# A change to a kernel

A Trainium2 kernel in Tile for eight cores. Each change is traced through the code before it is run; then its result is given, and at the end why.

## The inputs

From the reference program:

~~~python
kernel_name = 'mk_macaron_d1_jaxref_r4_a3cb0b'
~~~

The reference program's inputs, by name, type and shape, before any split over the cores:

~~~text
L0_attn_x: bfloat16 [2, 2048, 256]
L0_attn_Wq: bfloat16 [256, 256]
L0_attn_bq: bfloat16 [256]
L0_attn_Wk: bfloat16 [256, 1024]
L0_attn_bk: bfloat16 [1024]
L0_attn_Wv: bfloat16 [256, 1024]
L0_attn_bv: bfloat16 [1024]
L0_attn_Wo: bfloat16 [1024, 256]
L0_attn_bo: bfloat16 [256]
L0_attn_Wc: bfloat16 [16, 64]
L0_ffn_W_r: bfloat16 [256, 256]
L0_ffn_W_k: bfloat16 [256, 256]
L0_ffn_W_v: bfloat16 [256, 256]
L0_ffn_mu_r: bfloat16 [256]
L0_ffn_mu_k: bfloat16 [256]
~~~

## The kernel

This version passes the check below.

~~~python
import numpy as np
from concourse import bass, mybir
bf16 = mybir.dt.bfloat16
f32 = mybir.dt.float32
AF = mybir.ActivationFunctionType
OP = mybir.AluOpType
ALL = ("core_a", "core_b", "hbm")
G8 = [list(range(8))]
EPS = 1e-5
def input_shard_spec():
    return {
        "L0_attn_x": ("core_a", None, None),
        "L0_attn_Wq": (None, ALL),
        "L0_attn_bq": (ALL,),
        "L0_attn_Wk": (None, ALL),
        "L0_attn_bk": (ALL,),
        "L0_attn_Wv": (None, ALL),
    }
def _select_table():
    t = np.zeros((8, 32, 8), np.float32)
    for c in range(8):
        b, r = divmod(c, 4)
        for i in range(4):
            k = 4 * i + r - 1
            if k >= 0:
                t[c, k, i] = 1.0
                t[c, 8 * (k // 4) + 4 * b + k % 4, 4 + i] = 1.0
    return t
def kernel(tc, ins, outs):
    nc = tc.nc
    x = ins["L0_attn_x"]
    W = {k: ins["L0_ffn_W_" + k] for k in "rkv"}
    table = nc.inline_tensor(_select_table(), name="halo_select")
    from contextlib import ExitStack
    with ExitStack() as es:
        cst = es.enter_context(tc.sbuf_pool(name="cst", bufs=1))
        sm = es.enter_context(tc.sbuf_pool(name="sm", bufs=8))
        wk = es.enter_context(tc.sbuf_pool(name="wk", bufs=4))
        pp = es.enter_context(tc.sbuf_pool(name="pp", bufs=4))
        ps_o = es.enter_context(tc.psum_pool(name="ps_o", bufs=2))
        es_x = es.enter_context(ExitStack())
        ps_x = es_x.enter_context(tc.psum_pool(name="ps_x", bufs=5))
        es.enter_context(tc.manual_schedule())
        def const(shape, dt, name):
            return cst.tile(shape, dt, name=name)
        wld = {k: const([128, 2, 256], bf16, "wld_" + k) for k in "rkv"}
        xb = const([128, 4, 256], bf16, "xb")
        xh = const([16, 256], bf16, "xh")
        sel32 = const([32, 8], f32, "sel32")
        mu = const([128, 2, 2], bf16, "mu")
        wq = const([128, 2, 32], bf16, "wq")
        wc = const([32, 128], bf16, "wc")
        bq = const([32, 1], bf16, "bq")
        bk = const([128, 1], bf16, "bk")
        wkk = const([128, 2, 128], bf16, "wkk")
        wv = const([128, 2, 128], bf16, "wv")
        wo = const([128, 8, 256], bf16, "wo")
        bv = const([128, 8], bf16, "bv")
        bo = const([128, 256], bf16, "bo")
        xa = [const([128, 8, 256], bf16, f"xa{i}") for i in range(4)]
        yr = [const([128, 8, 128], bf16, f"yr{i}") for i in range(4)]
        og = [const([128, 8, 256], bf16, f"og{i}") for i in range(4)]
        hal = const([32, 256], bf16, "hal")
        V = [[const([128, 4, 2, 65], bf16, f"v{b}{i}") for i in range(4)] for b in range(2)]
        ident = const([128, 128], bf16, "ident")
        mhalf = const([128, 4], f32, "mhalf")
        dummy = const([128, 1], f32, "dummy")
        wz = const([128, 512], bf16, "wz")
        nc.vector.memset(wz[:], 0.0)
        nc.vector.memset(ident[:], 1.0)
        nc.vector.memset(mhalf[:], -0.5)
        nc.scalar.dma_start(out=mu[:, 1, :], in_=ins["L0_ffn_mu_k"].rearrange("(a p) -> p a", p=128))
        nc.scalar.dma_start(out=wld["k"][:], in_=W["k"].rearrange("(a p) c -> p a c", p=128))
        nc.scalar.dma_start(out=xh[:], in_=x[0].rearrange("(k p) f -> k p f", p=128)[:, 127, :])
        pid = nc.sync.partition_id()
        rr = nc.sync.snap(pid % 4) if hasattr(nc.sync, "snap") else pid % 4
        xv = x[0].rearrange("(i q p) f -> q p i f", i=4, q=4, p=128)
        nc.sync.dma_start(out=xb[:, 0, :], in_=xv[bass.ds(rr, 1), :, 0, :].rearrange("o p f -> (o p) f"))
        nc.sync.dma_start(out=sel32[:], in_=table[bass.ds(pid, 1), :, :].rearrange("o p f -> (o p) f"))
        nc.scalar.dma_start(out=mu[:, 0, :], in_=ins["L0_ffn_mu_r"].rearrange("(a p) -> p a", p=128))
        nc.scalar.dma_start(out=wld["r"][:], in_=W["r"].rearrange("(a p) c -> p a c", p=128))
        nc.scalar.dma_start(out=wld["v"][:], in_=W["v"].rearrange("(a p) c -> p a c", p=128))
        nc.sync.dma_start(out=xb[:, 1:4, :], in_=xv[bass.ds(rr, 1), :, 1:4, :].rearrange("o p i f -> (o p) i f"))
        warm_t = ps_x.tile([128, 512], f32, tag="warm", bufs=1, name="warm")
        def warm(n, cols=512):
            for _ in range(n):
                nc.tensor.matmul(warm_t[:, 0:cols], lhsT=wz[:, 0:128], rhs=wz[:, 0:cols], start=True, stop=True,
                                 skip_group_check=True)
        warm(8)
        nc.gpsimd.affine_select(out=ident[:], in_=ident[:], pattern=[[-1, 128]], compare_op=OP.is_equal,
                                fill=0.0, base=0, channel_multiplier=1)
        nc.gpsimd.memset(wc[:], 0.0)
        nc.scalar.activation(dummy[:], mhalf[:, 0:1], AF.Exp)
        nc.sync.dma_start(out=wq[:], in_=ins["L0_attn_Wq"].rearrange("(a p) c -> p a c", p=128))
        nc.sync.dma_start(out=wc[0:16, 0:64], in_=ins["L0_attn_Wc"][:, :])
        nc.sync.dma_start(out=wc[16:32, 64:128], in_=ins["L0_attn_Wc"][:, :])
        nc.sync.dma_start(out=bq[:], in_=ins["L0_attn_bq"].rearrange("(p o) -> p o", o=1))
        nc.sync.dma_start(out=bk[:], in_=ins["L0_attn_bk"].rearrange("(p o) -> p o", o=1))
        nc.sync.dma_start(out=wkk[:], in_=ins["L0_attn_Wk"].rearrange("(a p) c -> p a c", p=128))
        nc.sync.dma_start(out=wv[:], in_=ins["L0_attn_Wv"].rearrange("(a p) c -> p a c", p=128))
        nc.sync.dma_start(out=wo[:], in_=ins["L0_attn_Wo"].rearrange("(a p) c -> p a c", p=128))
        nc.sync.dma_start(out=bv[:], in_=ins["L0_attn_bv"].rearrange("(a p) -> p a", p=128))
        nc.sync.dma_start(out=bo[:], in_=ins["L0_attn_bo"][:].partition_broadcast(128))
        cc = es.enter_context(tc.collective(
            replica_groups=G8, sems=16,
            shared_outs=[t[:] for t in xa + yr + og] + [hal[:]]))
        sems = list(cc.sems)
        def bcast(dst, src, **kw):
            s = sems.pop(0)
            inc = cc.remote_dma_broadcast_einops(dst, src, remote_sem=s, **kw)
            cc.wait_inc(s, inc, acquire=[dst])
        x_open = [True]
        early = [True]
        def psum(shape, dt, name):
            if x_open[0]:
                return ps_x.tile(shape, dt, tag="x", name=name)
            return ps_o.tile(shape, dt, tag="o", name=name)
        def copy_out(dst, src):
            if early[0]:
                nc.scalar.copy(dst, src)
            else:
                nc.vector.tensor_copy(dst, src)
        def ln_stats(src, n):
            st = sm.tile([n, 6], f32, name="st", tag="st")
            nc.vector.bn_stats(st[:], src)
            mv = sm.tile([n, 2], f32, name="mv", tag="mv")
            nc.vector.bn_aggr(mv[:], st[:])
            ve = sm.tile([n, 1], f32, name="ve", tag="ve")
            nc.vector.tensor_scalar(ve[:], mv[:, 1:2], EPS, None, op0=OP.add)
            rs = sm.tile([n, 1], f32, name="rs", tag="rs")
            if early[0]:
                nc.gpsimd.tensor_tensor(rs[:], ve[:], mhalf[:n, 0:1], op=OP.pow)
            return mv, rs, ve
        def ln_pow(st, n):
            if not early[0]:
                nc.gpsimd.tensor_tensor(st[1][:], st[2][:], mhalf[:n, 0:1], op=OP.pow)
        def ln_apply(src, dst, st):
            nc.vector.tensor_scalar(dst, src, st[0][:, 0:1], st[1][:], op0=OP.subtract, op1=OP.mult)
        def transposed(src):
            pt = psum([128, 2, 128], bf16, "ptx")
            for ct in range(2):
                nc.tensor.transpose(pt[:, ct, :], src[:, ct * 128:(ct + 1) * 128], ident[:])
            return pt
        wT = {}
        def ffn(xt, resid, out, halo=None):
            pk = psum([128, 2, 128], f32, "pk")
            for s in range(2):
                if s == 1 and halo is not None:
                    halo()
                for jt in range(2):
                    for ct in range(2):
                        nc.tensor.matmul(pk[:, jt, :], lhsT=wT["k"][s][:, ct, jt * 128:(jt + 1) * 128],
                                         rhs=xt[:, ct, 1 - s:129 - s], start=(s == 0 and jt == 0 and ct == 0),
                                         stop=(s == 1 and ct == 1), skip_group_check=True)
            rk = wk.tile([128, 2, 128], bf16, name="rk", tag="rk")
            if early[0]:
                nc.scalar.activation(rk[:], pk[:], AF.Relu)
            else:
                nc.vector.tensor_scalar(rk[:], pk[:], 0.0, None, op0=OP.max)
            pr = psum([128, 256], f32, "pr")
            n = 0
            for s in range(2):
                for ct in range(2):
                    nc.tensor.matmul(pr[:], lhsT=xt[:, ct, 1 - s:129 - s], rhs=wT["r"][s][:, ct, :],
                                     start=(n == 0), stop=(n == 3))
                    n += 1
            if early[0]:
                yield 0.8
            k2 = wk.tile([128, 2, 128], bf16, name="k2", tag="k2")
            nc.vector.tensor_tensor(k2[:], rk[:], rk[:], op=OP.mult)
            th = wk.tile([128, 256], f32, name="th", tag="th")
            nc.scalar.activation(th[:], pr[:], AF.Tanh, scale=0.5)
            if not early[0]:
                yield 0.8
            pv = psum([128, 256], f32, "pv")
            for jt in range(2):
                nc.tensor.matmul(pv[:], lhsT=k2[:, jt, :], rhs=wT["v"][:, jt, :], start=(jt == 0), stop=(jt == 1))
            if early[0]:
                yield 0.3
            u = wk.tile([128, 256], f32, name="u", tag="u")
            nc.vector.scalar_tensor_tensor(u[:], th[:], 1.0, pv[:], op0=OP.add, op1=OP.mult)
            nc.vector.tensor_tensor(out, u[:], resid, op=OP.add)
        xnh = const([16, 256], bf16, "xnh")
        xt1 = [const([128, 2, 129], bf16, f"xt1_{i}") for i in range(4)]
        x1 = [const([128, 256], f32, f"x1_{i}") for i in range(4)]
        phs = const([128, 2, 4], bf16, "phs")
        def stage1(i):
            st = ln_stats(xb[:, i, :], 128)
            yield 0
            assert early[0]
            xn = wk.tile([128, 256], bf16, name="xn", tag="xn")
            ln_apply(xb[:, i, :], xn[:], st)
            pt = transposed(xn)
            if early[0]:
                yield 0.1
            copy_out(xt1[i][:, :, 1:129], pt[:])
            nc.gpsimd.tensor_copy(xt1[i][:, :, 0:1], phs[:, :, i:i + 1])
            yield 0
            yield from ffn(xt1[i], xb[:, i, :], x1[i][:])
            st = ln_stats(x1[i][:], 128)
            yield 0
            if not early[0]:
                ln_pow(st, 128)
                yield 0
            xn2 = wk.tile([128, 256], bf16, name="xn2", tag="xn")
            ln_apply(x1[i][:], xn2[:], st)
            pt = transposed(xn2)
            if early[0]:
                yield 0.1
            xs = wk.tile([128, 2, 128], bf16, name="xs", tag="xs")
            copy_out(xs[:], pt[:])
            if not early[0]:
                yield 0
            bcast(xa[i][:], xs[:].rearrange("p a t -> p (a t)"), repeat="R p f -> S p R f")
        sel = const([32, 8], bf16, "sel")
        muf = const([128, 2, 2], f32, "muf")
        omu = const([128, 2, 2], f32, "omu")
        wT["v"] = const([128, 2, 256], bf16, "wvT")
        for k in "kr":
            wT[k] = (const([128, 2, 256], bf16, f"w{k}T1"), const([128, 2, 256], bf16, f"w{k}T2"))
        def weight_t(k):
            pt = ps_x.tile([128, 2, 256], bf16, tag="x", name="pt")
            for ct in range(2):
                for dt_ in range(2):
                    nc.tensor.transpose(pt[:, ct, dt_ * 128:(dt_ + 1) * 128],
                                        wld[k][:, dt_, ct * 128:(ct + 1) * 128], ident[:])
            return pt
        s1 = [stage1(i) for i in range(4)]
        sth = ln_stats(xh[:], 16)
        nc.vector.tensor_copy(muf[:, 1, :], mu[:, 1, :])
        nc.vector.tensor_scalar(omu[:, 1, :], mu[:, 1, :], -1.0, 1.0, op0=OP.mult, op1=OP.add)
        ptk = weight_t("k")
        for s, m_ in ((0, muf), (1, omu)):
            for ct in range(2):
                nc.scalar.activation(wT["k"][s][:, ct, :], ptk[:, ct, :], AF.Copy, scale=m_[:, 1, ct:ct + 1])
        warm(1)
        next(s1[0])
        ln_apply(xh[:], xnh[:], sth)
        nc.vector.tensor_copy(sel[:], sel32[:])
        nc.vector.tensor_copy(muf[:, 0, :], mu[:, 0, :])
        nc.vector.tensor_scalar(omu[:, 0, :], mu[:, 0, :], -1.0, 1.0, op0=OP.mult, op1=OP.add)
        ptr = weight_t("r")
        for ct in range(2):
            nc.scalar.activation(wT["r"][1][:, ct, :], ptr[:, ct, :], AF.Copy, scale=omu[:, 0, ct:ct + 1])
        ph = ps_x.tile([128, 2, 4], f32, tag="x", name="ph")
        for ct in range(2):
            nc.tensor.matmul(ph[:, ct, :], lhsT=xnh[:, ct * 128:(ct + 1) * 128], rhs=sel[0:16, 0:4],
                             start=True, stop=True)
        next(s1[0])
        nc.vector.tensor_copy(phs[:], ph[:])
        ptv = weight_t("v")
        next(s1[0])
        warm(2, 256)
        nc.vector.tensor_tensor(wT["r"][0][:], ptr[:], muf[:, 0, :].unsqueeze(2).to_broadcast([128, 2, 256]), op=OP.mult)
        nc.scalar.mul(wT["v"][:], ptv[:], 0.25)
        next(s1[1])
        next(s1[0])
        next(s1[0])
        next(s1[1])
        next(s1[1])
        wqT = const([32, 2, 128], bf16, "wqT")
        wqc = const([128, 2, 128], bf16, "wqc")
        bqc = const([128, 1], f32, "bqc")
        bkf = const([128, 1], f32, "bkf")
        bvb = const([128, 8, 128], bf16, "bvb")
        bias_o = const([128, 256], f32, "bias_o")
        x1b = [const([128, 256], f32, f"x1b_{i}") for i in range(4)]
        def prep_q():
            pq = psum([32, 2, 128], bf16, "pq")
            for ct in range(2):
                nc.tensor.transpose(pq[:, ct, :], wq[:, ct, :], ident[:])
            nc.scalar.copy(wqT[:], pq[:])
            yield
            pw = psum([128, 2, 128], f32, "pw")
            for ct in range(2):
                nc.tensor.matmul(pw[:, ct, :], lhsT=wqT[:, ct, :], rhs=wc[:], start=True, stop=True)
            nc.scalar.copy(wqc[:], pw[:])
            pb = psum([128, 1], f32, "pb")
            nc.tensor.matmul(pb[:], lhsT=wc[:], rhs=bq[:], start=True, stop=True)
            nc.scalar.copy(bqc[:], pb[:])
            nc.scalar.copy(bkf[:], bk[:])
        def prep_bias():
            nc.gpsimd.tensor_copy(bvb[:], bv[:].unsqueeze(2).to_broadcast([128, 8, 128]))
            yield 0
            yield 0
            pbo = psum([128, 256], f32, "pbo")
            for kt in range(8):
                nc.tensor.matmul(pbo[:], lhsT=bvb[:, kt, :], rhs=wo[:, kt, :], start=(kt == 0), stop=(kt == 7))
            nc.vector.tensor_tensor(bias_o[:], pbo[:], bo[:], op=OP.add)
            yield 1.0
        qT = [[const([128, 512], bf16, f"qT{b}{i}") for i in range(4)] for b in range(2)]
        kT = [[const([128, 512], bf16, f"kT{b}{i}") for i in range(4)] for b in range(2)]
        Y = [const([128, 8, 128], bf16, f"Y{i}") for i in range(4)]
        rec = const([128, 2, 8, 4], f32, "rec")
        def project(b, i):
            xv_ = xa[i][:].rearrange("p r (a t) -> p a r t", a=2)
            for w_, bias_, dst in ((wqc, bqc, qT[b][i]), (wkk, bkf, kT[b][i])):
                p_ = psum([128, 512], f32, "pqk")
                for ct in range(2):
                    nc.tensor.matmul(p_[:], lhsT=w_[:, ct, :], rhs=xv_[:, ct, 4 * b:4 * b + 4, :],
                                     start=(ct == 0), stop=(ct == 1))
                if early[0] and w_ is wkk:
                    nc.scalar.activation(dst[:], p_[:], AF.Identity, bias=bias_[:])
                else:
                    nc.vector.tensor_scalar(dst[:], p_[:], bias_[:], None, op0=OP.add)
            yield 1.06
            p_ = psum([128, 4, 128], f32, "pvv")
            for q in range(4):
                for ct in range(2):
                    nc.tensor.matmul(p_[:, q, :], lhsT=xv_[:, ct, 4 * b + q, :], rhs=wv[:, ct, :],
                                     start=(ct == 0), stop=(ct == 1))
            nc.vector.tensor_copy(V[b][i][:, :, :, 0:64], p_[:].rearrange("p q (h l) -> p q h l", h=2))
            yield 0.53
        def finalize(i):
            tail = i == 3
            nc.gpsimd.tensor_tensor(x1b[i][:], x1[i][:], bias_o[:], op=OP.add)
            yield 0
            pt = psum([128, 8, 128], bf16, "pty")
            for kt in range(8):
                nc.tensor.transpose(pt[:, kt, :], yr[i][:, kt, :], ident[:])
            yT = wk.tile([128, 8, 128], bf16, name="yT", tag="yT")
            nc.vector.tensor_copy(yT[:], pt[:])
            yield 0.55
            po = psum([128, 256], f32, "po")
            for kt in range(8):
                nc.tensor.matmul(po[:], lhsT=yT[:, kt, :], rhs=wo[:, kt, :], start=(kt == 0), stop=(kt == 7))
            x2 = wk.tile([128, 256], f32, name="x2", tag="x2")
            nc.vector.tensor_tensor(x2[:], po[:], x1b[i][:], op=OP.add)
            st = ln_stats(x2[:], 128)
            yield 1.05
            ln_pow(st, 128)
            yield 0
            xn3 = wk.tile([128, 256], bf16, name="xn3", tag="xn3")
            ln_apply(x2[:], xn3[:], st)
            pt = transposed(xn3)
            xt = wk.tile([128, 2, 129], bf16, name="xt3", tag="xt3")
            copy_out(xt[:, :, 1:129], pt[:])
            yield 0.1
            bcast(hal[8 * i:8 * i + 8, :], xn3[127:128, :], repeat="R p f -> S (R p) f")
            yield 0
            yield 0
            def halo():
                ph = psum([128, 2, 1], f32, "ph3")
                n = 8 * (i + 1)
                for ct in range(2):
                    nc.tensor.matmul(ph[:, ct, :], lhsT=hal[0:n, ct * 128:(ct + 1) * 128],
                                     rhs=sel[0:n, 4 + i:5 + i], start=True, stop=True)
                nc.vector.tensor_copy(xt[:, :, 0:1], ph[:])
            ob = wk.tile([128, 256], bf16, name="ob", tag="ob")
            if not tail:
                halo()
                yield 0.05
            yield from ffn(xt, x2[:], ob[:], halo=halo if tail else None)
            yield 0
            bcast(og[i][:], ob[:], repeat="R p f -> S p R f")
            for b in range(2):
                nc.sync.dma_start(out=outs[0][b, 512 * i:512 * i + 512, :].rearrange("(r p) f -> p r f", p=128),
                                  in_=og[i][:, 4 * b:4 * b + 4, :])
        steps = [(b, g, p) for g in range(8) for b in range(2) for p in range(g + 1)]
        S_t, P_t, acc_t = {}, {}, {}
        def qk(t):
            b, g, p = steps[t]
            S = S_t[t] = ps_s.tile([128, 2, 512], f32, tag="S", name="S")
            for kt in range(2):
                d = 128 if (p == g and kt == 1) else 0
                ki, kq = divmod(2 * p + kt, 4)
                for h in range(2):
                    hs = slice(64 * h, 64 * h + 64)
                    nc.tensor.matmul(S[:, h, 256 * kt:256 * kt + 256 - d],
                                     lhsT=kT[b][ki][hs, kq * 128:(kq + 1) * 128],
                                     rhs=qT[b][g // 2][hs, 256 * (g % 2) + d:256 * (g % 2) + 256],
                                     start=True, stop=True)
        def softexp(t):
            b, g, p = steps[t]
            S = S_t.pop(t)
            P = P_t[t] = pp.tile([128, 2, 512], bf16, tag="P", name="P")
            n = 384 if p == g else 512
            nc.scalar.activation(P[:, :, 0:n], S[:, :, 0:n], AF.Exp, scale=0.125)
            if p == g:
                for kt in range(2):
                    nc.gpsimd.affine_select(out=P[:, :, 256 * kt:256 * kt + 128], in_=P[:, :, 256 * kt:256 * kt + 128],
                                            pattern=[[0, 2], [1, 128]], compare_op=OP.is_ge, fill=0.0,
                                            base=0, channel_multiplier=-1)
        def av(t):
            b, g, p = steps[t]
            P = P_t.pop(t)
            if p == 0:
                acc_t[(b, g)] = [ps_a.tile([128, 2, 2, 65], f32, tag=f"acc{z}", name=f"acc{z}") for z in range(2)]
            acc = acc_t[(b, g)]
            for kt in range(2):
                ki, kq = divmod(2 * p + kt, 4)
                for h in range(2):
                    for qb in range(2):
                        if p == g and kt == 1 and qb == 0:
                            continue
                        col = 256 * kt + 128 * qb - (128 if p == g and kt == 1 else 0)
                        for z in range(2):
                            zs = slice(64 * z, 64 * z + 64)
                            nc.tensor.matmul(acc[z][:, h, qb, :], lhsT=P[zs, h, col:col + 128],
                                             rhs=V[b][ki][zs, kq, h, :],
                                             start=(p == 0 and kt == 0 and h == 0 and qb == 0),
                                             stop=(p == g and kt == qb), skip_group_check=True)
            if p == g:
                lo = wk.tile([128, 2, 2, 65], f32, name="lo", tag="lo")
                nc.vector.tensor_copy(lo[:], acc[0][:])
                u = wk.tile([128, 2, 2, 65], f32, name="su", tag="su")
                nc.vector.tensor_tensor(u[:], lo[:], acc[1][:], op=OP.add)
                rc = rec[:, b, g, :].rearrange("p (h q) -> p h q", h=2)
                nc.vector.reciprocal(rc, u[:, :, :, 64])
                i = g // 2
                s0 = 4 * b + 2 * (g % 2)
                nc.vector.tensor_tensor(
                    Y[i][:, s0:s0 + 2, :].rearrange("p q (h l) -> p h q l", h=2), u[:, :, :, 0:64],
                    rc.unsqueeze(3).to_broadcast([128, 2, 2, 64]), op=OP.mult)
        def hop(task):
            for c in task:
                return c
            return None
        def drain(task):
            for _ in task:
                pass
        pq_ = prep_q()
        hop(s1[0])
        hop(s1[1])
        hop(s1[2])
        hop(pq_)
        hop(s1[0])
        warm(2, 256)
        hop(s1[0])
        hop(s1[1])
        hop(s1[2])
        hop(s1[1])
        hop(s1[2])
        drain(pq_)
        hop(s1[3])
        hop(s1[2])
        hop(s1[1])
        hop(s1[1])
        hop(s1[2])
        hop(s1[3])
        hop(s1[3])
        proj = {(b, i): project(b, i) for i in range(4) for b in range(2)}
        hop(proj[(0, 0)])
        hop(s1[2])
        for b in range(2):
            for i in range(4):
                nc.gpsimd.memset(V[b][i][:, :, :, 64:65], 1.0)
        es_x.close()
        x_open[0] = False
        ps_s = es.enter_context(tc.psum_pool(name="ps_s", bufs=2))
        ps_a = es.enter_context(tc.psum_pool(name="ps_a", bufs=1))
        qk(0)
        hop(proj[(0, 0)])
        hop(proj[(1, 0)])
        hop(s1[2])
        early[0] = False
        bias_task = prep_bias()
        active = [proj[(1, 0)], s1[2]]
        waiting = [proj[(0, 1)], s1[3], proj[(1, 1)], bias_task, proj[(0, 2)], proj[(1, 2)], proj[(0, 3)], proj[(1, 3)]]
        start_at = {}
        sends = {}
        credit = 0.0
        turn = 0
        def run_background(credit):
            nonlocal turn
            done = set()
            while credit > 0:
                while len(active) < 2 and waiting:
                    active.append(waiting.pop(0))
                cand = [a_ for a_ in active if id(a_) not in done]
                if not cand:
                    break
                task = cand[turn % len(cand)]
                c = hop(task)
                if c is None:
                    active.remove(task)
                else:
                    done.add(id(task))
                    credit -= c
                    turn += 1
            return credit
        for t in range(len(steps)):
            b, g, p = steps[t]
            if t + 1 < len(steps):
                b1, g1, p1 = steps[t + 1]
                if p1 == 0 and g1 % 2 == 0:
                    drain(s1[g1 // 2])
                    drain(proj[(b1, g1 // 2)])
                qk(t + 1)
            softexp(t)
            for i in sends.pop(t, ()):
                bcast(yr[i][:], Y[i][:], rearrange="R p S f -> S p R f")
            if t in start_at:
                drain(bias_task)
                waiting.append(start_at.pop(t))
            credit = min(credit + (0.45 if p < g else 0.35), 1.0)
            late = t >= 1 and steps[t - 1][2] == 0
            if late:
                credit = run_background(credit)
            if t >= 1:
                av(t - 1)
                bb, gg, p_ = steps[t - 1]
                if bb == 1 and gg % 2 == 1 and p_ == gg and gg < 7:
                    sends[t + 2] = [gg // 2]
                    start_at[t + 4] = finalize(gg // 2)
            if not late:
                credit = run_background(credit)
        av(len(steps) - 1)
        for task in active + waiting:
            drain(task)
        bcast(yr[3][:], Y[3][:], rearrange="R p S f -> S p R f")
        early_tail = True
        drain(finalize(3))
~~~

## The check

Each version is built for the chip and then run in the instruction-level simulator with its race detector on. The run must end, and the outputs must be finite and agree with the reference within bounds. A version can fail by a data race, a semaphore race, a deadlock, NaN or inf, wrong values, a read of memory that it has not written, or a refusal by the build. The simulator fills memory that was never written with NaN and refuses most reads of bytes that still belong to an earlier tile. Tile gives a tile its slot at its first write; tiles of one tag take their slots in the order in which the code first writes them, while other ready work may be reordered; a deadlock over slots is found when the kernel is built.

## Change 1, to the kernel above

~~~diff
--- before.py
+++ after.py
@@ -17,7 +17,7 @@
         "L0_attn_Wv": (None, ALL),
     }
 def _select_table():
-    t = np.zeros((8, 32, 8), np.float32)
+    t = np.zeros((8, 32, 24), np.float32)
     for c in range(8):
         b, r = divmod(c, 4)
         for i in range(4):
@@ -25,6 +25,7 @@
             if k >= 0:
                 t[c, k, i] = 1.0
                 t[c, 8 * (k // 4) + 4 * b + k % 4, 4 + i] = 1.0
+                t[c, 4 * b + k % 4, 8 + 4 * (k // 4) + i] = 1.0
     return t
 def kernel(tc, ins, outs):
     nc = tc.nc
@@ -35,18 +36,19 @@
     with ExitStack() as es:
         cst = es.enter_context(tc.sbuf_pool(name="cst", bufs=1))
         sm = es.enter_context(tc.sbuf_pool(name="sm", bufs=8))
-        wk = es.enter_context(tc.sbuf_pool(name="wk", bufs=4))
+        wk = es.enter_context(tc.sbuf_pool(name="wk", bufs=3))
         pp = es.enter_context(tc.sbuf_pool(name="pp", bufs=4))
-        ps_o = es.enter_context(tc.psum_pool(name="ps_o", bufs=2))
-        es_x = es.enter_context(ExitStack())
+        es_p = es.enter_context(ExitStack())
+        es_p.enter_context(tc.manual_schedule())
+        ps_o = es_p.enter_context(tc.psum_pool(name="ps_o", bufs=2))
+        es_x = es_p.enter_context(ExitStack())
         ps_x = es_x.enter_context(tc.psum_pool(name="ps_x", bufs=5))
-        es.enter_context(tc.manual_schedule())
         def const(shape, dt, name):
             return cst.tile(shape, dt, name=name)
         wld = {k: const([128, 2, 256], bf16, "wld_" + k) for k in "rkv"}
         xb = const([128, 4, 256], bf16, "xb")
         xh = const([16, 256], bf16, "xh")
-        sel32 = const([32, 8], f32, "sel32")
+        sel32 = const([32, 24], f32, "sel32")
         mu = const([128, 2, 2], bf16, "mu")
         wq = const([128, 2, 32], bf16, "wq")
         wc = const([32, 128], bf16, "wc")
@@ -61,6 +63,13 @@
         yr = [const([128, 8, 128], bf16, f"yr{i}") for i in range(4)]
         og = [const([128, 8, 256], bf16, f"og{i}") for i in range(4)]
         hal = const([32, 256], bf16, "hal")
+        fl = const([1, 16], f32, "fl")
+        fr = const([1, 8, 16], f32, "fr")
+        bad = const([1, 1], mybir.dt.int32, "bad")
+        ones = const([128, 1], bf16, "ones")
+        Ys = const([128, 8, 4, 128], bf16, "Ys")
+        yrs = const([128, 8, 4, 128], bf16, "yrs")
+        hals = const([8, 1024], bf16, "hals")
         V = [[const([128, 4, 2, 65], bf16, f"v{b}{i}") for i in range(4)] for b in range(2)]
         ident = const([128, 128], bf16, "ident")
         mhalf = const([128, 4], f32, "mhalf")
@@ -90,6 +99,8 @@
         nc.gpsimd.affine_select(out=ident[:], in_=ident[:], pattern=[[-1, 128]], compare_op=OP.is_equal,
                                 fill=0.0, base=0, channel_multiplier=1)
         nc.gpsimd.memset(wc[:], 0.0)
+        nc.gpsimd.memset(fl[:], 0.0)
+        nc.gpsimd.memset(ones[:], 1.0)
         nc.scalar.activation(dummy[:], mhalf[:, 0:1], AF.Exp)
         nc.sync.dma_start(out=wq[:], in_=ins["L0_attn_Wq"].rearrange("(a p) c -> p a c", p=128))
         nc.sync.dma_start(out=wc[0:16, 0:64], in_=ins["L0_attn_Wc"][:, :])
@@ -102,8 +113,8 @@
         nc.sync.dma_start(out=bv[:], in_=ins["L0_attn_bv"].rearrange("(a p) -> p a", p=128))
         nc.sync.dma_start(out=bo[:], in_=ins["L0_attn_bo"][:].partition_broadcast(128))
         cc = es.enter_context(tc.collective(
-            replica_groups=G8, sems=16,
-            shared_outs=[t[:] for t in xa + yr + og] + [hal[:]]))
+            replica_groups=G8, sems=20,
+            shared_outs=[t[:] for t in xa + yr + og] + [hal[:], fr[:], yrs[:], hals[:]]))
         sems = list(cc.sems)
         def bcast(dst, src, **kw):
             s = sems.pop(0)
@@ -212,7 +223,7 @@
             if not early[0]:
                 yield 0
             bcast(xa[i][:], xs[:].rearrange("p a t -> p (a t)"), repeat="R p f -> S p R f")
-        sel = const([32, 8], bf16, "sel")
+        sel = const([32, 24], bf16, "sel")
         muf = const([128, 2, 2], f32, "muf")
         omu = const([128, 2, 2], f32, "omu")
         wT["v"] = const([128, 2, 256], bf16, "wvT")
@@ -419,6 +430,26 @@
         def drain(task):
             for _ in task:
                 pass
+        def guard_flag():
+            good = wk.tile([128, 64], f32, name="good", tag="good")
+            recf = rec[:].rearrange("p b g q -> p (b g q)")
+            nc.vector.tensor_scalar(good[:], recf, 1e-15, None, op0=OP.is_ge)
+            nc.vector.scalar_tensor_tensor(good[:], recf, 1e15, good[:], op0=OP.is_le, op1=OP.mult)
+            cnt = sm.tile([128, 1], f32, name="cnt", tag="cnt")
+            nc.vector.tensor_reduce(cnt[:], good[:], axis=mybir.AxisListType.X, op=OP.add)
+            cntb = sm.tile([128, 1], bf16, name="cntb", tag="cntb")
+            nc.vector.tensor_copy(cntb[:], cnt[:])
+            yield 0
+            pc = psum([1, 1], f32, "pc")
+            nc.tensor.matmul(pc[:], lhsT=cntb[:], rhs=ones[:], start=True, stop=True)
+            nc.vector.tensor_copy(fl[:, 0:1], pc[:])
+            yield 0
+            bcast(fr[:], fl[:], repeat="R p f -> S p R f")
+            yield 0
+        def guard_load():
+            tot = sm.tile([1, 1], f32, name="tot", tag="tot")
+            nc.vector.tensor_reduce(tot[:], fr[:, :, 0], axis=mybir.AxisListType.X, op=OP.add)
+            nc.vector.tensor_scalar(bad[:], tot[:], 8 * 128 * 64 - 0.5, None, op0=OP.is_lt)
         pq_ = prep_q()
         hop(s1[0])
         hop(s1[1])
@@ -447,8 +478,8 @@
                 nc.gpsimd.memset(V[b][i][:, :, :, 64:65], 1.0)
         es_x.close()
         x_open[0] = False
-        ps_s = es.enter_context(tc.psum_pool(name="ps_s", bufs=2))
-        ps_a = es.enter_context(tc.psum_pool(name="ps_a", bufs=1))
+        ps_s = es_p.enter_context(tc.psum_pool(name="ps_s", bufs=2))
+        ps_a = es_p.enter_context(tc.psum_pool(name="ps_a", bufs=1))
         qk(0)
         hop(proj[(0, 0)])
         hop(proj[(1, 0)])
@@ -509,5 +540,102 @@
         for task in active + waiting:
             drain(task)
         bcast(yr[3][:], Y[3][:], rearrange="R p S f -> S p R f")
-        early_tail = True
-        drain(finalize(3))
+        fin = finalize(3)
+        gf = guard_flag()
+        hop(fin)
+        drain(gf)
+        hop(fin)
+        hop(fin)
+        hop(fin)
+        hop(fin)
+        hop(fin)
+        guard_load()
+        drain(fin)
+        es_p.close()
+        flag = nc.values_load(bad[0:1, 0:1], min_val=0, max_val=1)
+        with tc.If(flag == 1, preferred_fallthrough_block=False):
+            with ExitStack() as ex:
+                ex.enter_context(tc.manual_schedule())
+                early[0] = True
+                x_open[0] = True
+                ps_big = ex.enter_context(tc.psum_pool(name="ps_big", bufs=1))
+                ps_x = ex.enter_context(tc.psum_pool(name="ps_r", bufs=3))
+                rb = ex.enter_context(tc.sbuf_pool(name="rb", bufs=1))
+                r1 = ex.enter_context(tc.sbuf_pool(name="r1", bufs=1))
+                for b in range(2):
+                    for j in range(16):
+                        n = 128 * (j + 1)
+                        qi, qq = divmod(j, 4)
+                        for h in range(2):
+                            hs = slice(64 * h, 64 * h + 64)
+                            Sp = ps_big.tile([128, 2048], f32, tag="big", name="Sp")
+                            for k0 in range(0, n, 512):
+                                kn = min(512, n - k0)
+                                nc.tensor.matmul(Sp[:, k0:k0 + kn], lhsT=qT[b][qi][hs, qq * 128:qq * 128 + 128],
+                                                 rhs=kT[b][k0 // 512][hs, 0:kn], start=True, stop=True)
+                            Ss = rb.tile([128, 2048], f32, tag="Ss", name="Ss")
+                            for k0 in range(0, n, 512):
+                                kn = min(512, n - k0)
+                                nc.vector.tensor_scalar(Ss[:, k0:k0 + kn], Sp[:, k0:k0 + kn], 0.125, None, op0=OP.mult)
+                            nc.gpsimd.affine_select(out=Ss[:, n - 128:n], in_=Ss[:, n - 128:n], pattern=[[-1, 128]],
+                                                    compare_op=OP.is_ge, fill=-3e38, base=0, channel_multiplier=1)
+                            nm = sm.tile([128, 1], f32, name="nm", tag="nm")
+                            nc.vector.tensor_reduce(nm[:], Ss[:, 0:n], axis=mybir.AxisListType.X, op=OP.max)
+                            nc.vector.tensor_scalar(nm[:], nm[:], -1.0, None, op0=OP.mult)
+                            Pq = rb.tile([128, 2048], bf16, tag="Pq", name="Pq")
+                            l_ = sm.tile([128, 1], f32, name="l_", tag="l_")
+                            nc.scalar.activation(Pq[:, 0:n], Ss[:, 0:n], AF.Exp, bias=nm[:], accum_out=l_[:])
+                            rl = sm.tile([128, 1], f32, name="rl", tag="rl")
+                            nc.vector.reciprocal(rl[:], l_[:])
+                            PT = rb.tile([128, 16, 128], bf16, tag="PT", name="PT")
+                            for k0 in range(0, j + 1, 8):
+                                m = min(8, j + 1 - k0)
+                                pt = ps_x.tile([128, 8, 128], bf16, tag="x", name="ptp")
+                                for k in range(m):
+                                    nc.tensor.transpose(pt[:, k, :], Pq[:, (k0 + k) * 128:(k0 + k + 1) * 128], ident[:])
+                                nc.vector.tensor_copy(PT[:, k0:k0 + m, :], pt[:, 0:m, :])
+                            pa = ps_x.tile([128, 64], f32, tag="x", name="pa")
+                            for k in range(j + 1):
+                                nc.tensor.matmul(pa[:], lhsT=PT[:, k, :], rhs=V[b][k // 4][:, k % 4, h, 0:64],
+                                                 start=(k == 0), stop=(k == j))
+                            nc.vector.tensor_scalar(Ys[:, 4 * b + qq, qi, 64 * h:64 * h + 64], pa[:], rl[:], None, op0=OP.mult)
+                bcast(yrs[:].rearrange("p r i f -> p r (i f)"), Ys[:].rearrange("p r i f -> p r (i f)"),
+                      rearrange="R p S f -> S p R f")
+                og2 = r1.tile([128, 4, 256], bf16, name="og2_", tag="og2_")
+                xn4 = r1.tile([128, 4, 256], bf16, name="xn4", tag="xn4")
+                x2s = r1.tile([128, 4, 256], f32, name="x2s", tag="x2s")
+                xts = r1.tile([128, 4, 2, 129], bf16, name="xts", tag="xts")
+                for i in range(4):
+                    pt = ps_x.tile([128, 8, 128], bf16, tag="x", name="pty2")
+                    for kt in range(8):
+                        nc.tensor.transpose(pt[:, kt, :], yrs[:, kt, i, :], ident[:])
+                    yT = wk.tile([128, 8, 128], bf16, name="yT", tag="yT")
+                    nc.vector.tensor_copy(yT[:], pt[:])
+                    po = ps_x.tile([128, 256], f32, tag="x", name="po2")
+                    for kt in range(8):
+                        nc.tensor.matmul(po[:], lhsT=yT[:, kt, :], rhs=wo[:, kt, :], start=(kt == 0), stop=(kt == 7))
+                    nc.vector.tensor_tensor(x2s[:, i, :], po[:], x1b[i][:], op=OP.add)
+                    st = ln_stats(x2s[:, i, :], 128)
+                    ln_apply(x2s[:, i, :], xn4[:, i, :], st)
+                    pt = ps_x.tile([128, 2, 128], bf16, tag="x", name="ptx2")
+                    for ct in range(2):
+                        nc.tensor.transpose(pt[:, ct, :], xn4[:, i, ct * 128:(ct + 1) * 128], ident[:])
+                    nc.vector.tensor_copy(xts[:, i, :, 1:129], pt[:])
+                bcast(hals[:], xn4[127:128, :, :].rearrange("p i f -> p (i f)"), repeat="R p f -> S (R p) f")
+                for i in range(4):
+                    ph = ps_x.tile([128, 2, 1], f32, tag="x", name="ph4")
+                    for ct in range(2):
+                        for q in range(i + 1):
+                            nc.tensor.matmul(ph[:, ct, :], lhsT=hals[:, q * 256 + ct * 128:q * 256 + (ct + 1) * 128],
+                                             rhs=sel[0:8, 8 + 4 * q + i:9 + 4 * q + i], start=(q == 0), stop=(q == i))
+                    nc.vector.tensor_copy(xts[:, i, :, 0:1], ph[:])
+                    for _ in ffn(xts[:, i], x2s[:, i, :], og2[:, i, :]):
+                        pass
+                s_og = sems.pop(0)
+                inc = sum(cc.remote_dma_broadcast_einops(xa[i][:], og2[:, i, :], remote_sem=s_og,
+                                                         repeat="R p f -> S p R f") for i in range(4))
+                cc.wait_inc(s_og, inc, acquire=[xa[i][:] for i in range(4)])
+                for b in range(2):
+                    for i in range(4):
+                        nc.sync.dma_start(out=outs[0][b, 512 * i:512 * i + 512, :].rearrange("(r p) f -> p r f", p=128),
+                                          in_=xa[i][:, 4 * b:4 * b + 4, :])
~~~

### Trace

**Step 1. The hunks in order.**
- `_select_table` widens from 8 to 24 columns and adds one entry at row `4*b + k%4`, column `8 + 4*(k//4) + i`.
- `wk` goes from 4 to 3 buffers. `es_p` now owns `manual_schedule`, `ps_o`, `es_x`, and later `ps_s` and `ps_a`.
- `sel32` and `sel` become `[32, 24]`.
- New constants: `fl`, `fr`, `bad`, `ones`, `Ys`, `yrs`, `hals`. Two gpsimd memsets fill `fl` and `ones`.
- The collective takes 20 semaphores and three more shared outputs.
- `guard_flag` and `guard_load` are added and interleaved with `finalize(3)`.
- `es_p.close()`, `values_load`, then a `tc.If` holding a safe softmax and a second output write. `early_tail` disappears; nothing read it.

**Step 2. Table indices.** The largest k is 4*3+3-1 = 14, so the largest new column is 8+4*3+3 = 23, below 24. The old uses `sel[0:16, 0:4]` and `sel[0:n, 4+i:5+i]` read columns 0 to 7, whose entries are unchanged. The DMA `table[bass.ds(pid, 1), :, :]` now carries `[32, 24]` into `[32, 24]`, and `tensor_copy(sel[:], sel32[:])` matches.

**Step 3. Does `wk` with three slots deadlock in written order?** A deadlock needs a fourth tile of a tag written before the first one's last reader is written.
- `rk` spans the early `yield 0.8`. The hops run s1[0] fourth then fifth; s1[1] fourth only after s1[0]'s fifth; s1[2] fourth after s1[1]'s fifth. At most one is live.
- `th` spans `yield 0.3`: s1[0] reaches its sixth hop before s1[1]'s fifth, and s1[1]'s sixth precedes s1[2]'s fifth. On these early hops one is live.
- `xn` is written and transposed in one hop. Late `xs` spans one `yield 0`.
- `x2`, `xt3`, `ob` and `yT` belong to `finalize`. `while len(active) < 2` admits at most two tasks, and the final drain runs them one after another. Two live, three slots.
- `lo`, `su` and `good` have no reader outside their own hop or call.

Three slots are enough on this order.

**Step 4. SBUF bytes per partition.** Constants come to about 126,790: `xa` and `og` 16,384 each, `yr`, `Y`, `qT`, `kT`, `Ys`, `yrs` 8,192 each, `V` 8,320, the rest smaller. `wk` is about 11,104 * 3 = 33,312, `pp` 8,192, `sm` about 2,560. Inside the branch `rb` is 8,192+4,096+4,096 = 16,384 and `r1` about 10,272. The sum is about 197,510. The Trainium skill's SBUF page gives roughly 208 KiB usable, 212,992, so about 15 KB remains, and 32-byte padding of the small tiles costs a few hundred.

**Step 5. PSUM.** `es_p.close()` releases `ps_a`, `ps_s` and `ps_o`. `ps_big` holds 2048 fp32, four banks; `ps_r` has three slots of at most 2 KiB (`[128, 8, 128]` bf16). That is seven of eight banks. Does `psum()` reach the new pool? `ps_x` is a variable of `kernel`, rebound before use, and `x_open[0] = True`, so the closure sees it. `ffn` takes `pk`, `pr`, `pv`: three tiles, and the pool has three slots.

**Step 6. Semaphores.** The old 16 go to xa, yr, hal and og, four each. New pops: `fr`, `yrs`, `hals`, `s_og`. That makes 20, so `sems.pop(0)` never meets an empty list.

**Step 7. The guard value.** At `guard_flag`, `av(len(steps) - 1)` has been written, so all 2*8*4 = 64 columns of `rec` have a writer. `good` is 1 or 0; `cnt` is fp32 and reaches 64, exact in `cntb` bf16. The matmul has 128 rows, M=1, N=1, and yields 8192. `fl` was wholly zeroed by gpsimd, then column 0 is overwritten by VectorE, so the 16 sent values are all defined. `fr[:, :, 0]` has eight values, total 65536. The comparison is against 65535.5 with `is_lt`: 65536 gives 0. The values are exact in fp32, so with ordinary softmax denominators the branch is not taken, and every core computes the same flag.

**Step 8. The guard's order and operands.** The hops of `fin`: first writes `x1b`, then `gf` drains, then five hops reach the yield after the `hal` broadcast. `guard_load` reads `fr`, whose acquire came in `bcast(fr[:], fl[:], ...)`. Does the extra broadcast make a cycle among cores? Each core sends yr[3], fr, hal, og in the same order, and the `fl` inputs need only local work, so no core waits on a later send of another. `pc` uses the two-slot `ps_o` tag and is copied at once. VectorE reads only one PSUM input in that copy.

**Step 9. The flag load.** `bad` is int32, written by `tensor_scalar` before `values_load`, and Tile orders the read. `manual_schedule` has been left by then; `cc` is still open. Whether the builder minds leaving it while the collective stays open is not in the printed lines.

**Step 10. The branch must build even if skipped.** The Q·K operands are `[64, 128]` and `[64, kn]` from the same 64 partitions; each matmul covers at most 512 columns in one bank. `affine_select` runs on SBUF `Ss`, not PSUM. `activation` with a `[128,1]` bias and an fp32 `accum_out` is legal. Each of `Ss`, `Pq`, `PT` is read only over its written columns. For j=0, n=128 and one block; j=7, n=1024, eight blocks in one pass; j=15, n=2048, two passes of eight. `hals` `[8, 1024]` fits `[1, 1024]` from eight ranks, and `sel[0:8, ...]` matches its eight rows. `ffn(xts[:, i], ...)` indexes an AP of `[128, 2, 129]`.

**Step 11. Results if it were entered.** `Ys[:, 4*b + qq, qi, ...]` places block 4*qi+qq as `Y` did, and `yrs[:, kt, i, :]` is read as `yr[i][:, kt, :]` was. `s_og` waits for the sum of four increments, so partial arrivals do not pass. The second write of `outs[0]` follows the first under Tile's dependencies.

**Step 12. Weighing.** No certain fault was found. The riskiest new access is the reading of `fr` and then `bad` into the branch; `cc.wait_inc(s, inc, acquire=[dst])` closes the first, and the 65536 against 65535.5 comparison keeps the normal path. The remaining doubt is a builder refusal of remote DMA, waits or a nested manual schedule inside `tc.If`, on which the printed lines say nothing. The forecast is a pass.

Verdict before the run: it passes the check (chance of passing: 69 in 100).

### Result

The version passed the check.

## Why change 1 passed

A near version deadlocked:

~~~text
concourse.bass_interp.DeadlockException: Deadlock detected!
Tile yr2_148 (needed by I-201, InstRemoteDMABroadcastHostgenTriggerAnt from kernel.py::115) is waiting for a slot of tag 'yr2' (without tag= or offset=, a tile's tag is its name) of pool 'cst' (bufs=1); all of that tag's slots are held by yr2_136.
If the tiles on a line above must be live at the same time, raise bufs= for their tag or give some of them another tag.
Core 0, ins I-202, InstRegisterAlu from kernel.py::115 deadlocked waiting for instruction I-201, InstRemoteDMABroadcastHostgenTriggerAnt from kernel.py::115 to start in instruction I-202
[cut]
~~~

From that version to this one (the hunks that bear on the fault; one other is left out):

~~~diff
--- before.py
+++ after.py
@@ -68,7 +68,7 @@
         bad = const([1, 1], mybir.dt.int32, "bad")
         ones = const([128, 1], bf16, "ones")
-        Y2 = const([128, 8, 4, 128], bf16, "Y2")
-        yr2 = const([128, 8, 4, 128], bf16, "yr2")
-        hal2 = const([8, 1024], bf16, "hal2")
+        Ys = const([128, 8, 4, 128], bf16, "Ys")
+        yrs = const([128, 8, 4, 128], bf16, "yrs")
+        hals = const([8, 1024], bf16, "hals")
         V = [[const([128, 4, 2, 65], bf16, f"v{b}{i}") for i in range(4)] for b in range(2)]
         ident = const([128, 128], bf16, "ident")
@@ -115,5 +115,5 @@
         cc = es.enter_context(tc.collective(
             replica_groups=G8, sems=20,
-            shared_outs=[t[:] for t in xa + yr + og] + [hal[:], fr[:], yr2[:], hal2[:]]))
+            shared_outs=[t[:] for t in xa + yr + og] + [hal[:], fr[:], yrs[:], hals[:]]))
         sems = list(cc.sems)
         def bcast(dst, src, **kw):
@@ -599,6 +599,6 @@
                                 nc.tensor.matmul(pa[:], lhsT=PT[:, k, :], rhs=V[b][k // 4][:, k % 4, h, 0:64],
                                                  start=(k == 0), stop=(k == j))
-                            nc.vector.tensor_scalar(Y2[:, 4 * b + qq, qi, 64 * h:64 * h + 64], pa[:], rl[:], None, op0=OP.mult)
-                bcast(yr2[:].rearrange("p r i f -> p r (i f)"), Y2[:].rearrange("p r i f -> p r (i f)"),
+                            nc.vector.tensor_scalar(Ys[:, 4 * b + qq, qi, 64 * h:64 * h + 64], pa[:], rl[:], None, op0=OP.mult)
+                bcast(yrs[:].rearrange("p r i f -> p r (i f)"), Ys[:].rearrange("p r i f -> p r (i f)"),
                       rearrange="R p S f -> S p R f")
                 og2 = r1.tile([128, 4, 256], bf16, name="og2_", tag="og2_")
@@ -609,5 +609,5 @@
                     pt = ps_x.tile([128, 8, 128], bf16, tag="x", name="pty2")
                     for kt in range(8):
-                        nc.tensor.transpose(pt[:, kt, :], yr2[:, kt, i, :], ident[:])
+                        nc.tensor.transpose(pt[:, kt, :], yrs[:, kt, i, :], ident[:])
                     yT = wk.tile([128, 8, 128], bf16, name="yT", tag="yT")
                     nc.vector.tensor_copy(yT[:], pt[:])
~~~

Each `const` returns `cst.tile(shape, dt, name=name)`, from a pool with `bufs=1`. By the message, without `tag=` a tile's tag is its name. The new constants therefore must not reuse a name that a loop generates, before or after them, where the two tiles must be live at the same time. `yr = [const(..., f"yr{i}") ...]` generates `yr2`, and the `Y` list generates `Y2`. The passing lines use `"Ys"`, `"yrs"` and `"hals"`, which no other constant carries.

The near version had `yr2 = const([128, 8, 4, 128], bf16, "yr2")`. Counting the tiles in the order of the code, `yr2_136` is the loop's third `yr` tile, and `yr2_148`, twelve tiles later, is the new one. Both are listed in `shared_outs=`. The message says I-201, a remote-broadcast trigger, needs `yr2_148` while the only slot is held by `yr2_136`. The earlier tile is still needed later by `finalize(2)`, so the slot cannot come free first.

`Y2` collided too, but the message names only `yr2`; the effect of the `Y2` collision alone is not run. `hal2` repeated no name, so its renaming is inert. The rule comes from the message.

On a chip. No chip run of this version is shown, and a pass in the simulator leaves that open.

The trace in hindsight. The forecast was right. The trace did not reach this cause: no step compares the new names with those that the loops generate, and Step 12 names the read of `fr` and `bad` as the riskiest access. Step 6 counts the semaphores and Step 4 the bytes, but neither looks at the tags of `cst`.



The pass settles the doubt left open in Steps 9 and 12: the builder accepts the collective kept open past `es_p`, and remote sends and a manual schedule inside `tc.If`. That point rested on behaviour the code does not show. Step 7's counts imply that the arm is not entered on ordinary inputs, so the results argued in Step 11 were likely not run.

To carry over. When a change adds tiles to a one-buffer pool whose tag is the tile's name, compare each new name with every name that the loops build with a format string, such as `f"yr{i}"` at i = 2.
